# A change to a kernel

A Trainium2 kernel in Tile for eight cores. Each change is traced through the code before it is run; then its result is given, and at the end why.

## The inputs

From the reference program:

~~~python
kernel_name = 'mk_hybrid_d1_jaxref_r8_d919fb'
~~~

The reference program's inputs, by name, type and shape, before any split over the cores:

~~~text
L0_attn_a_x: bfloat16 [4, 1024, 128]
L0_attn_a_w_qkv: bfloat16 [384, 128]
L0_attn_a_w_fc: bfloat16 [128, 128]
L0_attn_a_b_fc: bfloat16 [128]
L0_attn_a_gamma: bfloat16 [128]
L0_attn_a_beta: bfloat16 [128]
L0_attn_b_Wq: bfloat16 [128, 1024]
L0_attn_b_Wk: bfloat16 [128, 512]
L0_attn_b_Wv: bfloat16 [128, 512]
L0_attn_b_Wo: bfloat16 [1024, 128]
L0_ffn_gate_w: bfloat16 [128, 8]
L0_ffn_w1: bfloat16 [8, 128, 512]
L0_ffn_w2: bfloat16 [8, 512, 128]
~~~

## The kernel

This version passes the check below. Lines that stand in the diff are not repeated here, as marked.

~~~python
import math
import ml_dtypes
import numpy as np
from concourse import bass, mybir
from concourse.kernels.custom_comms.operand import DstId, remote_transfer
from concourse.libnrt import PhysicalAddress, get_dma_mask_from_physical, logical_to_physical_core_id
F = mybir.ActivationFunctionType
A = mybir.AluOpType
X = mybir.AxisListType.X
f32 = mybir.dt.float32
bf = mybir.dt.bfloat16
i32 = mybir.dt.int32
POOL = mybir.EngineType.Pool
SP = mybir.EngineType.SP
ACT = mybir.EngineType.Activation
B, S, D = 4, 1024, 128
P = 128
NE = 8
HF = 512
# ... lines 20 to 27 stand in the diff
        "L0_attn_b_Wq": (None, "hbm"),
        "L0_attn_b_Wk": (None, "hbm"),
        "L0_attn_b_Wv": (None, "hbm"),
        "L0_attn_b_Wo": ("hbm", None),
    }
def _consts():
    t = np.arange(S, dtype=np.float32)
    inv = 1.0 / 10000.0 ** (np.arange(0, D, 2, dtype=np.float32) / D)
    fr = np.outer(t, inv)
    emb = np.concatenate((fr, fr), axis=-1)
    cos = np.cos(emb).T
# ... lines 39 to 56 stand in the diff
    def phys(r):
        return logical_to_physical_core_id(base + r, arm.node_id_4, trn_type="TRN2")
    return rank, phys
def _sends(arm, items, sem):
    rank, phys = _arm_core(arm)
    taken = 0
    out = []
    for target, src, dst, n in items:
        pd = phys(target)
        free = get_dma_mask_from_physical(arm.pa.phys, pd) & ~taken
        mine = [e for e in range(16) if free >> e & 1][:n]
        assert len(mine) == n, (arm, target)
        mask = sum(1 << e for e in mine)
        taken |= mask
        pa = PhysicalAddress.from_phys(pd)
        out.append(remote_transfer(dst_ids=[DstId(rid=pa.rid, pnc=pa.pnc)], dma_engine_mask=mask, remote_sem=sem.sem, src=src, dst=dst))
    return out
def kernel(tc, ins, outs):
    nc = tc.nc
# ... lines 76 to 255 stand in the diff
        V.tensor_copy(pT[:], pT_p[:])
# ... lines 257 to 374 stand in the diff
                    j = 2 * jj + w
                    q0 = 128 if diag and w == 1 else 0
                    T.matmul(s_p[:, w, :, q0:256], lhsT=kT[:, g, j * P:(j + 1) * P], rhs=qT[:, g, i, :, q0:256], start=True, stop=True)
                if not diag:
                    SC.activation(Pt[:, 2 * jj:2 * jj + 2].rearrange("p a b c -> p (a b c)"), s_p[:].rearrange("p a b c -> p (a b c)"), F.Exp, scale=SCALE)
                else:
                    SC.activation(Pt[:, 2 * jj].rearrange("p b c -> p (b c)"), s_p[:, 0].rearrange("p b c -> p (b c)"), F.Exp, scale=SCALE)
                    SC.activation(Pt[:, 2 * jj + 1, :, 128:256], s_p[:, 1, :, 128:256], F.Exp, scale=SCALE)
                    for w in range(2):
                        ap = Pt[:, 2 * jj + w, :, 128 * w:128 * w + 128]
                        G.affine_select(ap, ap, pattern=[[0, 2], [1, 128]], compare_op=A.is_ge, fill=0.0, base=0, channel_multiplier=-1)
            for hh in range(2):
                hd = 2 * g + hh
                o_p = pb.tile([P, 2, D + 1], f32, name="b")
                for s in range(2):
                    for j in range(nch):
                        T.matmul(o_p[:, s, :], lhsT=Pt[:, j, hh, s::2], rhs=Vt[:, j, hd, :], start=j == 0, stop=j == nch - 1)
                ri = wp.tile([P, 2], f32, name="ri", bufs=4)
                V.reciprocal(ri[:], o_p[:, :, D])
                for s in range(2):
                    if hd == 0:
                        V.tensor_scalar(att[:, i, s, :], o_p[:, s, 0:D], ri[:, s:s + 1], None, A.mult)
# ... lines 397 to 413 stand in the diff
        cc.remote_dma_fused(_sends(arm, [(0, x4[:], outbuf[:, rank], 8)], sem))
    for arm in tc.SwitchCoreId([POOL, SP, ACT], n=128):
        rank, _ = _arm_core(arm)
        if rank == 0:
            cc.wait_inc(sem, 64, acquire=[outbuf[:]])
            for b in range(4):
                eng = nc.sync if b % 2 == 0 else nc.scalar
                eng.dma_start(out=outs[0][b].rearrange("(r k p s) d -> p r k s d", r=2, k=2, s=2), in_=outbuf[:, 2 * b:2 * b + 2].rearrange("p r (k s) d -> p r k s d", s=2))
~~~

## The check

Each version is built for the chip and then run in the instruction-level simulator with its race detector on. The run must end, and the outputs must be finite and agree with the reference within bounds. A version can fail by a data race, a semaphore race, a deadlock, NaN or inf, wrong values, a read of memory that it has not written, or a refusal by the build. The simulator fills memory that was never written with NaN and refuses most reads of bytes that still belong to an earlier tile. Tile gives a tile its slot at its first write; tiles of one tag take their slots in the order in which the code first writes them, while other ready work may be reordered; a deadlock over slots is found when the kernel is built.

## Change 1, to the kernel above

~~~diff
--- before.py
+++ after.py
@@ -20,8 +20,8 @@
 CAP = 256
 EPS = 1e-5
 SCALE = 1.0 / math.sqrt(128.0)
-ROUNDS = 6
-RADIX = 17.0
+ROUNDS = 5
+RADIX = 16.0
 def input_shard_spec():
     return {
         "L0_attn_a_x": (("core_a", "core_b"), None, None),
@@ -39,18 +39,21 @@
     sin = np.sin(emb).T.copy()
     sin[:64] *= -1.0
     eye = np.eye(P, dtype=np.float32)
-    cb = np.concatenate([eye, cos, sin], axis=1).astype(ml_dtypes.bfloat16)
+    cen = eye - np.float32(1.0 / P)
     p = np.arange(P)
+    before = (p[:, None] < p[None, :]).astype(np.float32)
+    early = np.concatenate([eye, cen, before, np.ones((P, P), np.float32)], axis=1).astype(ml_dtypes.bfloat16)
+    trig = np.stack([cos.reshape(P, 2, 512), sin.reshape(P, 2, 512)], axis=2).reshape(P, 2 * S).astype(ml_dtypes.bfloat16)
     m32 = (np.arange(32)[None, :] // 16 == ((p % 32) // 16)[:, None]).astype(np.float32)
     jp1 = ((p % 16) + 1).astype(np.float32)[:, None]
     hot = (p[:, None] == 16 * np.arange(8)[None, :]).astype(np.float32)
-    cen = eye - np.float32(1.0 / P)
-    cf = np.concatenate([eye, m32, jp1, hot, cen], axis=1).astype(np.float32)
+    late = np.concatenate([eye, m32, jp1, hot], axis=1).astype(np.float32)
     rep = np.zeros((64, 8, P), np.float32)
     for c in range(8):
         for m in range(P):
             rep[c * 8 + m // 16, c, m] = 1.0
-    return cb, cf, rep.reshape(64, 8 * P)
+    second = np.stack([np.zeros(P), np.ones(P)]).astype(ml_dtypes.bfloat16)
+    return early, cen, trig, late, rep.reshape(64, 8 * P), second
 def _arm_core(arm):
     rank = arm.logical % 8
     base = arm.logical - rank
@@ -76,180 +79,198 @@
     with (
         tc.sbuf_pool(name="cst", bufs=1) as cp,
         tc.sbuf_pool(name="wk", bufs=1) as wp,
-        tc.psum_pool(name="pa", bufs=2) as pa,
-        tc.psum_pool(name="pb", bufs=4) as pb,
+        tc.psum_pool(name="pa", bufs=3) as pa,
+        tc.psum_pool(name="pb", bufs=2) as pb,
     ):
         p_all = [cp.tile([P, 2, 4, NE], f32, name=f"p_all{k}") for k in range(2)]
         xn2T = cp.tile([P, S], bf, name="xn2T")
         parts = cp.tile([P, 2, 4, D], bf, name="parts")
         outbuf = cp.tile([P, 8, 4, D], bf, name="outbuf")
-        with tc.collective(replica_groups=[list(range(8))], shared_outs=[p_all[0][:], p_all[1][:], xn2T[:], parts[:], outbuf[:]], sems=5) as cc:
+        with tc.collective(replica_groups=[list(range(8))], shared_outs=[p_all[0][:, 1], p_all[1][:, 1], xn2T[:], parts[:], outbuf[:]], sems=6) as cc:
             _body(tc, nc, ins, outs, cp, wp, pa, pb, p_all, xn2T, parts, outbuf, cc)
 def _body(tc, nc, ins, outs, cp, wp, pa, pb, p_all, xn2T, parts, outbuf, cc):
     V, G, SC, T = nc.vector, nc.gpsimd, nc.scalar, nc.tensor
     x = ins["L0_attn_a_x"]
-    def pair_exchange(idx, make, acquire):
+    def exchange(idx, make, inc, acquire):
         sem = cc.sems[idx]
         for arm in tc.SwitchCoreId([POOL], n=128):
             rank, _ = _arm_core(arm)
             cc.remote_dma_fused(_sends(arm, make(rank), sem))
-        cc.wait_inc(sem, 16, acquire=acquire)
-    xb = cp.tile([P, 4, 2, D], bf, name="xb")
-    nc.sync.dma_start(out=xb[:], in_=x[0].rearrange("(k p s) d -> p k s d", p=P, s=2))
-    cbn, cfn, repn = _consts()
-    cb = cp.tile([P, cbn.shape[1]], bf, name="cb")
-    cf = cp.tile([P, cfn.shape[1]], f32, name="cf")
-    wqkv = cp.tile([P, D], bf, name="wv_a")
+        cc.wait_inc(sem, inc, acquire=acquire, expected_ns=1500)
+    early_n, cen_n, trig_n, late_n, rep_n, second_n = _consts()
+    early_d = nc.inline_tensor(early_n, name="early_const")
+    trig_d = nc.inline_tensor(trig_n, name="trig_const")
+    late_d = nc.inline_tensor(late_n, name="late_const")
+    rep_d = nc.inline_tensor(rep_n, name="rep_const")
+    second_d = nc.inline_tensor(second_n, name="second_const")
+    xb = cp.tile([P, 8, D], bf, name="xb")
+    for k in range(2):
+        nc.sync.dma_start(out=xb[:, 4 * k:4 * k + 4], in_=x[0, 512 * k:512 * k + 512].rearrange("(k p s) d -> p k s d", p=P, s=2))
+    early = cp.tile([P, 4 * P], bf, name="early")
+    nc.scalar.dma_start(out=early[:], in_=early_d[:, :])
+    wva = cp.tile([P, D], bf, name="wva")
+    nc.scalar.dma_start(out=wva[:], in_=ins["L0_attn_a_w_qkv"][2 * D:3 * D, :])
     wfc = cp.tile([P, D], bf, name="wfc")
-    cf_d = nc.inline_tensor(cfn, name="cf_const")
-    cb_d = nc.inline_tensor(cbn, name="cb_const")
-    nc.scalar.dma_start(out=cf[:], in_=cf_d[:, :])
-    nc.scalar.dma_start(out=cb[:, :P], in_=cb_d[:, :P])
-    nc.scalar.dma_start(out=wqkv[:], in_=ins["L0_attn_a_w_qkv"][2 * D:3 * D, :])
     nc.scalar.dma_start(out=wfc[:], in_=ins["L0_attn_a_w_fc"][:, :])
-    vecs = cp.tile([P, 3, D], bf, name="vecs")
-    for k, n in enumerate(["L0_attn_a_b_fc", "L0_attn_a_gamma", "L0_attn_a_beta"]):
+    r = nc.sync.snap(nc.sync.partition_id() % 2)
+    xo = cp.tile([P, 4, D], bf, name="xo")
+    nc.sync.dma_start(out=xo[:], in_=x[0][bass.ds(r * 512, 512), :].rearrange("(k p s) d -> p k s d", p=P, s=2))
+    second = cp.tile([P, P], bf, name="second")
+    nc.sync.dma_start(out=second[:], in_=second_d[bass.ds(r, 1), :].broadcast_to([P, P]))
+    bcol = cp.tile([P, 1], bf, name="bcol")
+    nc.scalar.dma_start(out=bcol[:], in_=ins["L0_attn_a_b_fc"][:, None])
+    vecs = cp.tile([P, 2, D], bf, name="vecs")
+    for k, n in enumerate(["L0_attn_a_gamma", "L0_attn_a_beta"]):
         nc.scalar.dma_start(out=vecs[:, k, :], in_=ins[n][None, :].broadcast_to([P, D]))
-    r = nc.sync.snap(nc.sync.partition_id() % 2)
-    xo = cp.tile([P, 2, 2, D], bf, name="xo")
-    nc.sync.dma_start(out=xo[:], in_=x[0][bass.ds(r * 512, 512), :].rearrange("(k p s) d -> p k s d", p=P, s=2))
+    SC.preload_act_table_set("natural_log_exp_and_others")
+    late = cp.tile([P, P + 41], f32, name="late")
+    nc.sync.dma_start(out=late[:], in_=late_d[:, :])
     gate = cp.tile([P, NE], bf, name="gate")
     nc.sync.dma_start(out=gate[:], in_=ins["L0_ffn_gate_w"][:, :])
+    rep = cp.tile([64, 8, P], f32, name="rep")
+    nc.sync.dma_start(out=rep[:], in_=rep_d[:, :].rearrange("q (c m) -> q c m", c=8))
     w1 = cp.tile([P, NE, HF], bf, name="w1")
-    nc.sync.dma_start(out=w1[:], in_=ins["L0_ffn_w1"].rearrange("e d f -> d e f"))
     w2 = cp.tile([P, NE, 4, D], bf, name="w2")
-    nc.sync.dma_start(out=w2[:], in_=ins["L0_ffn_w2"].rearrange("e (p c) d -> p e c d", c=4))
-    wq = cp.tile([P, 4, D], bf, name="wq")
-    wk = cp.tile([P, 2, D], bf, name="wk")
+    for k in range(2):
+        es = slice(4 * k, 4 * k + 4)
+        nc.sync.dma_start(out=w1[:, es], in_=ins["L0_ffn_w1"][es].rearrange("e d f -> d e f"))
+        nc.sync.dma_start(out=w2[:, es], in_=ins["L0_ffn_w2"][es].rearrange("e (p c) d -> p e c d", c=4))
+    wq = cp.tile([P, 4, 2, D], bf, name="wq")
+    wk = cp.tile([P, 2, 2, D], bf, name="wk")
     wv = cp.tile([P, 2, D], bf, name="wv")
     wo = cp.tile([P, 4, D], bf, name="wo")
-    nc.scalar.dma_start(out=wq[:], in_=ins["L0_attn_b_Wq"].rearrange("i (h d) -> i h d", d=D))
-    nc.scalar.dma_start(out=wk[:], in_=ins["L0_attn_b_Wk"].rearrange("i (h d) -> i h d", d=D))
-    nc.scalar.dma_start(out=wv[:], in_=ins["L0_attn_b_Wv"].rearrange("i (h d) -> i h d", d=D))
-    nc.scalar.dma_start(out=wo[:], in_=ins["L0_attn_b_Wo"].rearrange("(h d) o -> d h o", d=D))
-    nc.scalar.dma_start(out=cb[:, P:], in_=cb_d[:, P:])
-    rep = cp.tile([64, 8, P], f32, name="rep")
-    nc.scalar.dma_start(out=rep[:], in_=nc.inline_tensor(repn, name="rep_const")[:, :].rearrange("q (c m) -> q c m", c=8))
-    identb = cb[:, 0:P]
-    cosT = cb[:, P:P + S]
-    sinT = cb[:, P + S:P + 2 * S]
-    identf = cf[:, 0:P]
-    m32 = cf[:, P:P + 32]
-    jp1 = cf[:, P + 32:P + 33]
-    hot = cf[:, P + 33:P + 41]
-    cen = cf[:, P + 41:2 * P + 41]
-    wfcT_p = pb.tile([P, P], bf, name="b")
-    T.transpose(wfcT_p[:], wfc[:], identb)
-    wfcT = cp.tile([P, P], bf, name="wfcT")
-    V.tensor_copy(wfcT[:], wfcT_p[:])
-    m_p = pb.tile([P, P], f32, name="b")
-    T.matmul(m_p[:], lhsT=wqkv[:], rhs=wfcT[:], start=True, stop=True)
-    m_s = cp.tile([P, P], f32, name="m_s")
-    V.tensor_copy(m_s[:], m_p[:])
-    mc_p = pb.tile([P, P], f32, name="b")
-    T.matmul(mc_p[:], lhsT=cen, rhs=m_s[:], start=True, stop=True)
-    mc = cp.tile([P, P], f32, name="mc")
-    V.tensor_copy(mc[:], mc_p[:])
-    def rsqrt(var, n, name, out):
-        ve = wp.tile([P, n], f32, name=name + "_ve")
-        V.tensor_scalar(ve[:], var, EPS, None, A.add)
-        yi = wp.tile([P, n], i32, name=name + "_yi")
-        V.tensor_scalar(yi[:], ve[:].bitcast(i32), 1, None, A.logical_shift_right)
-        y0 = wp.tile([P, n], i32, name=name + "_yb")
-        V.tensor_scalar(y0[:], yi[:], -1.0, float(0x5F3759DF), A.mult, A.add)
-        y = y0[:].bitcast(f32)
-        for it in range(3):
-            t = wp.tile([P, n], f32, name=f"{name}_t{it}")
-            V.tensor_tensor(t[:], y, y, A.mult)
-            u = wp.tile([P, n], f32, name=f"{name}_u{it}")
-            V.scalar_tensor_tensor(u[:], t[:], -0.5, ve[:], A.mult, A.mult)
-            if it == 2:
-                yn = out
-            else:
-                yt = wp.tile([P, n], f32, name=f"{name}_y{it}")
-                yn = yt[:]
-            V.scalar_tensor_tensor(yn, u[:], 1.5, y, A.add, A.mult)
-            y = yn
-    def ln_stats(chunks, name):
+    nc.sync.dma_start(out=wk[:, :, 0, :], in_=ins["L0_attn_b_Wk"].rearrange("i (h d) -> i h d", d=D))
+    nc.sync.dma_start(out=wq[:, :, 0, :], in_=ins["L0_attn_b_Wq"].rearrange("i (h d) -> i h d", d=D))
+    nc.sync.dma_start(out=wv[:], in_=ins["L0_attn_b_Wv"].rearrange("i (h d) -> i h d", d=D))
+    nc.sync.dma_start(out=wo[:], in_=ins["L0_attn_b_Wo"].rearrange("(h d) o -> d h o", d=D))
+    trig = cp.tile([P, 2, 2, 512], bf, name="trig")
+    nc.sync.dma_start(out=trig[:], in_=trig_d[:, :].rearrange("p (n c t) -> p n c t", n=2, c=2))
+    identb = early[:, 0:P]
+    cenb = early[:, P:2 * P]
+    before = early[:, 2 * P:3 * P]
+    ones = early[:, 3 * P:4 * P]
+    identf = late[:, 0:P]
+    m32 = late[:, P:P + 32]
+    jp1 = late[:, P + 32:P + 33]
+    hot = late[:, P + 33:P + 41]
+    eps = cp.tile([P, 1], f32, name="eps")
+    V.memset(eps[:], EPS)
+    def rsqrt(out, var, name, scale=1.0):
+        n = out.shape[1]
+        lg = wp.tile([P, n], f32, name=name + "_lg", bufs=2)
+        SC.activation(lg[:], var, F.Ln, bias=eps[:, 0:1], scale=scale)
+        SC.activation(out, lg[:], F.Exp, scale=-0.5)
+    def ln_stats(chunks, name, group=2):
         n = len(chunks)
         st = wp.tile([P, n, 6], f32, name=name + "_st")
         mv = wp.tile([P, n, 2], f32, name=name + "_mv")
-        for c, ap in enumerate(chunks):
-            V.bn_stats(st[:, c, :], ap)
-            V.bn_aggr(mv[:, c, :], st[:, c, :])
         rs = wp.tile([P, n], f32, name=name + "_rs")
-        rsqrt(mv[:, :, 1], n, name, rs[:])
+        for g0 in range(0, n, group):
+            for c in range(g0, g0 + group):
+                V.bn_stats(st[:, c, :], chunks[c])
+            for c in range(g0, g0 + group):
+                V.bn_aggr(mv[:, c, :], st[:, c, :])
+            rsqrt(rs[:, g0:g0 + group], mv[:, g0:g0 + group, 1], name)
         return mv, rs
-    _, rs8 = ln_stats([xb[:, k, s, :] for k in range(4) for s in range(2)], "l0")
-    rhl = wp.tile([P, 8, 2], bf, name="rhl")
-    V.tensor_copy(rhl[:, :, 0], rs8[:])
-    V.tensor_tensor(rhl[:, :, 1], rs8[:], rhl[:, :, 0], A.subtract)
-    a_p = pb.tile([P, 2], f32, name="b")
+    mv8, rs8 = ln_stats([xb[:, c, :] for c in range(8)], "l0", group=4)
+    cenf = cp.tile([P, P], f32, name="cenf")
+    G.tensor_copy(cenf[:], cenb)
+    wvf = cp.tile([P, D], f32, name="wvf")
+    G.tensor_copy(wvf[:], wva[:])
+    bcf = cp.tile([P, 1], f32, name="bcf")
+    G.tensor_copy(bcf[:], bcol[:])
+    wct_p = pb.tile([P, P], f32, name="b")
+    T.matmul(wct_p[:], lhsT=wfc[:], rhs=cenb, start=True, stop=True)
+    wct = cp.tile([P, P], f32, name="wct")
+    SC.copy(wct[:], wct_p[:])
+    m_p = pb.tile([P, P], f32, name="b")
+    T.matmul(m_p[:], lhsT=wvf[:], rhs=wct[:], start=True, stop=True)
+    m_s = cp.tile([P, P], f32, name="m_s")
+    SC.copy(m_s[:], m_p[:])
+    mc_p = pb.tile([P, P], f32, name="b")
+    T.matmul(mc_p[:], lhsT=cenf[:], rhs=m_s[:], start=True, stop=True)
+    mc = cp.tile([P, P], f32, name="mc")
+    SC.copy(mc[:], mc_p[:])
+    y_p = pa.tile([P, P], f32, name="a")
+    T.matmul(y_p[:], lhsT=bcf[:, 0:1].broadcast_to([P, P]), rhs=cenf[:], start=True, stop=False)
+    rhl = wp.tile([P, 2, 8], bf, name="rhl")
+    V.tensor_copy(rhl[:, 0], rs8[:])
+    V.tensor_tensor(rhl[:, 1], rs8[:], rhl[:, 0], A.subtract)
+    a_p = pb.tile([P, 1], f32, name="b")
     for c in range(8):
-        T.matmul(a_p[:], lhsT=xb[:, c // 2, c % 2, :], rhs=rhl[:, c, :], start=c == 0, stop=c == 7)
+        for w in range(2):
+            T.matmul(a_p[:], lhsT=xb[:, c, :], rhs=rhl[:, w, c:c + 1], start=c == 0 and w == 0, stop=c == 7 and w == 1)
     a_s = wp.tile([P, 1], f32, name="a_s")
-    V.reduce_sum(a_s[:], a_p[:], axis=X)
-    y_p = pb.tile([P, P], f32, name="b")
-    T.matmul(y_p[:], lhsT=a_s[:, 0:1].broadcast_to([P, P]), rhs=mc[:], start=True, stop=True)
-    ybc = wp.tile([P, P], f32, name="ybc")
-    V.tensor_tensor(ybc[:], y_p[:], vecs[:, 0, :], A.add)
-    xoc = [xo[:, c // 2, c % 2, :] for c in range(4)]
-    _, rso = ln_stats(xoc, "l0o")
+    V.tensor_copy(a_s[:], a_p[:])
+    T.matmul(y_p[:], lhsT=a_s[:, 0:1].broadcast_to([P, P]), rhs=mc[:], start=False, stop=True)
+    df = wp.tile([P, 2, 4], f32, name="df")
+    V.tensor_tensor(df[:, 0], rs8[:, 4:8], rs8[:, 0:4], A.subtract)
+    V.tensor_tensor(df[:, 1], mv8[:, 4:8, 0], mv8[:, 0:4, 0], A.subtract)
+    rso = wp.tile([P, 4], f32, name="rso")
+    V.scalar_tensor_tensor(rso[:], df[:, 0], second[:, 0:1], rs8[:, 0:4], A.mult, A.add)
+    muo = wp.tile([P, 4], f32, name="muo")
+    V.scalar_tensor_tensor(muo[:], df[:, 1], second[:, 0:1], mv8[:, 0:4, 0], A.mult, A.add)
+    xno = wp.tile([P, 4, D], f32, name="xno")
+    for c in range(4):
+        V.tensor_scalar(xno[:, c, :], xo[:, c, :], muo[:, c:c + 1], rso[:, c:c + 1], A.subtract, A.mult)
+    xbeta = cp.tile([P, 4, D], f32, name="xbeta")
+    G.tensor_tensor(xbeta[:], xo[:], vecs[:, 1:2, :].broadcast_to([P, 4, D]), A.add)
     h = wp.tile([P, 4, D], f32, name="h")
+    hsq = wp.tile([P, 4, D], bf, name="hsq")
+    hg = wp.tile([P, 4, D], f32, name="hg")
+    ss = wp.tile([P, 4], f32, name="ss")
+    rsh = wp.tile([P, 4], f32, name="rsh")
+    x1 = cp.tile([P, 4, D], f32, name="x1")
+    for g in range(2):
+        cs = slice(2 * g, 2 * g + 2)
+        V.tensor_tensor(h[:, cs], xno[:, cs], y_p[:].rearrange("p (o d) -> p o d", o=1).broadcast_to([P, 2, D]), A.add)
+        for c in (2 * g, 2 * g + 1):
+            SC.activation(hsq[:, c], h[:, c], F.Square, accum_out=ss[:, c:c + 1])
+        rsqrt(rsh[:, cs], ss[:, cs], "l1", scale=1.0 / D)
+    for g in range(2):
+        cs = slice(2 * g, 2 * g + 2)
+        V.tensor_tensor(hg[:, cs], h[:, cs], vecs[:, 0:1, :].broadcast_to([P, 2, D]), A.mult)
     for c in range(4):
-        V.scalar_tensor_tensor(h[:, c, :], xoc[c], rso[:, c:c + 1], ybc[:], A.mult, A.add)
-    mvh, rsh = ln_stats([h[:, c, :] for c in range(4)], "l1")
-    xbeta = cp.tile([P, 4, D], f32, name="xbeta")
-    G.tensor_tensor(xbeta[:], xo[:].rearrange("p k s d -> p (k s) d"), vecs[:, 2:3, :].broadcast_to([P, 4, D]), A.add)
-    hn = wp.tile([P, 4, D], f32, name="hn")
-    for c in range(4):
-        V.tensor_scalar(hn[:, c, :], h[:, c, :], mvh[:, c, 0:1], rsh[:, c:c + 1], A.subtract, A.mult)
-    hg = wp.tile([P, 4, D], f32, name="hg")
-    V.tensor_tensor(hg[:], hn[:], vecs[:, 1:2, :].broadcast_to([P, 4, D]), A.mult)
-    x1 = cp.tile([P, 4, D], f32, name="x1")
-    V.tensor_tensor(x1[:], hg[:], xbeta[:], A.add)
-    def ffn(xin, k, out):
+        V.scalar_tensor_tensor(x1[:, c, :], hg[:, c, :], rsh[:, c:c + 1], xbeta[:, c, :], A.mult, A.add)
+    gatef = cp.tile([P, NE], f32, name="gatef")
+    G.tensor_copy(gatef[:], gate[:])
+    def ffn(xin, k, emit, middle):
         mv, rs = ln_stats([xin[:, c, :] for c in range(4)], f"f{k}")
+        SC.preload_act_table_set("gelu_apprx_tanh_and_others")
         xn = wp.tile([P, 4, D], f32, name="xn")
-        tp = pb.tile([P, 4, P], f32, name="b")
-        for c in range(4):
-            V.tensor_scalar(xn[:, c, :], xin[:, c, :], mv[:, c, 0:1], rs[:, c:c + 1], A.subtract, A.mult)
-            T.transpose(tp[:, c, :], xn[:, c, :], identf)
         xT = wp.tile([P, 4, P], bf, name="xT")
-        SC.copy(xT[:], tp[:])
         xTf = wp.tile([P, 4, P], f32, name="xTf")
-        V.tensor_copy(xTf[:], tp[:])
         sc_p = pb.tile([P, 4, NE], f32, name="b")
-        for c in range(4):
-            T.matmul(sc_p[:, c, :], lhsT=xTf[:, c, :], rhs=gatef[:], start=True, stop=True)
+        tp = pa.tile([P, 2, 4, P], f32, name="a")
+        for g in range(2):
+            cs = slice(2 * g, 2 * g + 2)
+            for c in (2 * g, 2 * g + 1):
+                V.tensor_scalar(xn[:, c, :], xin[:, c, :], mv[:, c, 0:1], rs[:, c:c + 1], A.subtract, A.mult)
+                T.transpose(tp[:, g, c % 2, :], xn[:, c, :], identf)
+            SC.copy(xT[:, cs], tp[:, g, 0:2])
+            V.tensor_copy(xTf[:, cs], tp[:, g, 0:2])
+            for c in (2 * g, 2 * g + 1):
+                T.matmul(sc_p[:, c, :], lhsT=xTf[:, c, :], rhs=gatef[:], start=True, stop=True)
         mx = wp.tile([P, 4], f32, name="mx")
         V.tensor_reduce(mx[:], sc_p[:], axis=X, op=A.max)
         sm = wp.tile([P, 4, NE], f32, name="sm")
         V.tensor_tensor(sm[:], sc_p[:], mx[:].rearrange("p (c o) -> p c o", o=1).broadcast_to([P, 4, NE]), A.subtract)
+        th = wp.tile([P, 4, NE], f32, name="th")
+        SC.activation(th[:], sm[:], F.Tanh, scale=0.5)
+        den = wp.tile([P, 4, NE], f32, name="den")
+        V.tensor_scalar(den[:], th[:], -1.0, 1.0, A.mult, A.add)
+        rec = wp.tile([P, 4, NE], f32, name="rec")
+        V.reciprocal(rec[:], den[:])
         ex = wp.tile([P, 4, NE], f32, name="ex")
-        SC.activation(ex[:], sm[:], F.Exp)
+        V.scalar_tensor_tensor(ex[:].rearrange("p c e -> p (c e)"), th[:].rearrange("p c e -> p (c e)"), 1.0, rec[:].rearrange("p c e -> p (c e)"), A.add, A.mult)
         es = wp.tile([P, 4], f32, name="es")
         V.tensor_reduce(es[:], ex[:], axis=X, op=A.add)
         ei = wp.tile([P, 4], f32, name="ei")
         V.reciprocal(ei[:], es[:])
-        po = cp.tile([P, 4, NE], f32, name=f"po{k}")
-        V.tensor_tensor(po[:], ex[:], ei[:].rearrange("p (c o) -> p c o", o=1).broadcast_to([P, 4, NE]), A.mult)
         pall = p_all[k]
-        def items(rank):
-            other = rank ^ 1
-            return [(rank, po[:], pall[:, rank % 2], 8), (other, po[:], pall[:, rank % 2], 8)]
-        pair_exchange(k, items, [pall[:]])
-        hT = []
-        O = []
-        for e in range(NE):
-            ht = wp.tile([P, 4, 512], bf, name=f"hT{e}", bufs=1)
-            hT.append(ht)
-            for q in range(2):
-                ps = pa.tile([P, 2, 512], f32, name="a")
-                for w in range(2):
-                    fc = 2 * q + w
-                    T.matmul(ps[:, w, :], lhsT=w1[:, e, fc::4], rhs=xT[:].rearrange("p c t -> p (c t)"), start=True, stop=True)
-                SC.activation(ht[:, 2 * q:2 * q + 2, :], ps[:], F.Gelu_apprx_tanh)
+        po = pall[:, 0]
+        V.tensor_tensor(po, ex[:], ei[:].rearrange("p (c o) -> p c o", o=1).broadcast_to([P, 4, NE]), A.mult)
+        exchange(k, lambda rank: [(rank ^ 1, po, pall[:, 1], 8)], 8, [pall[:, 1]])
         pT_p = pb.tile([64, P], f32, name="b")
         T.transpose(pT_p[:], pall[:].rearrange("p r c e -> p (r c e)"), identf)
         pT = wp.tile([64, P], f32, name="pT")
@@ -257,118 +278,162 @@
         pbp = pa.tile([P, 8, P], f32, name="a")
         for c in range(8):
             T.matmul(pbp[:, c, :], lhsT=rep[:, c, :], rhs=pT[:], start=True, stop=True)
-        pbs = wp.tile([P, S], f32, name="pbs")
-        SC.copy(pbs[:], pbp[:].rearrange("p c t -> p (c t)"))
         lo = wp.tile([P, 1], f32, name="lo0")
-        V.memset(lo[:], 0.0)
-        base = wp.tile([P, 1], f32, name="base0")
-        V.tensor_scalar(base[:], jp1, 1.0 / RADIX, None, A.mult)
-        thr = base
+        G.memset(lo[:], 0.0)
+        thr = wp.tile([P, 1], f32, name="base0")
+        G.tensor_scalar(thr[:], jp1, 1.0 / RADIX, None, A.mult)
         for it in range(ROUNDS):
             step = RADIX ** -(it + 1)
             scr = wp.tile([P, S], bf, name="scr")
             cnt = wp.tile([P, 1], f32, name=f"cnt{it}")
-            V.tensor_scalar(scr[:], pbs[:], thr[:], 0.0, A.is_ge, A.add, accum_out=cnt[:])
+            V.tensor_scalar(scr[:], pbp[:].rearrange("p c t -> p (c t)"), thr[:], 0.0, A.is_ge, A.add, accum_out=cnt[:])
             cT = wp.tile([P, 32], f32, name=f"cT{it}")
-            c32 = wp.tile([P, 32], f32, name=f"c32{it}")
-            V.tensor_copy(c32[:], cnt[:].broadcast_to([P, 32]))
-            V.transpose(cT[:], c32[:])
+            V.transpose(cT[:], cnt[:].broadcast_to([P, 32]))
             sc2 = wp.tile([P, 32], f32, name=f"sc2{it}")
             nj = wp.tile([P, 1], f32, name=f"nj{it}")
             V.scalar_tensor_tensor(sc2[:], cT[:], float(CAP), m32, A.is_ge, A.mult, accum_out=nj[:])
-            lon = wp.tile([P, 1], f32, name=f"lo{it + 1}")
             if it + 1 < ROUNDS:
                 bs = wp.tile([P, 1], f32, name=f"bs{it}")
-                V.scalar_tensor_tensor(bs[:], jp1, step / RADIX, lo[:], A.mult, A.add)
+                G.scalar_tensor_tensor(bs[:], jp1, step / RADIX, lo[:], A.mult, A.add)
                 tn = wp.tile([P, 1], f32, name=f"thr{it}")
                 V.scalar_tensor_tensor(tn[:], nj[:], step, bs[:], A.mult, A.add)
                 thr = tn
-            V.scalar_tensor_tensor(lon[:], nj[:], step, lo[:], A.mult, A.add)
-            lo = lon
-        lo_p = pb.tile([P, NE], f32, name="b")
-        T.matmul(lo_p[:], lhsT=lo[:].broadcast_to([P, P]), rhs=hot, start=True, stop=True)
-        ge = wp.tile([P, 4, NE], f32, name="ge")
-        V.tensor_tensor(ge[:], po[:], lo_p[:].rearrange("p (o e) -> p o e", o=1).broadcast_to([P, 4, NE]), A.is_ge)
-        gm = wp.tile([P, 4, NE], f32, name="gm")
-        V.tensor_tensor(gm[:], ge[:], po[:], A.mult)
+                lon = wp.tile([P, 1], f32, name=f"lo{it + 1}")
+                G.scalar_tensor_tensor(lon[:], nj[:], step, lo[:], A.mult, A.add)
+                lo = lon
+            else:
+                lh = wp.tile([P, 2], f32, name="lh")
+                V.scalar_tensor_tensor(lh[:, 0:1], nj[:], step, lo[:], A.mult, A.add)
+                los = wp.tile([P, 1], f32, name="los")
+                G.tensor_scalar(los[:], lo[:], step, None, A.add)
+                V.scalar_tensor_tensor(lh[:, 1:2], nj[:], step, los[:], A.mult, A.add)
+        lo_p = pb.tile([P, 2, NE], f32, name="b")
+        for w in range(2):
+            T.matmul(lo_p[:, w, :], lhsT=lh[:, w:w + 1].broadcast_to([P, P]), rhs=hot, start=True, stop=True)
+        hi = wp.tile([P, 8, NE], bf, name="hi")
+        pflat = pall[:].rearrange("p r c e -> p (r c) e")
+        V.tensor_tensor(hi[:], pflat, lo_p[:, 1:2, :].broadcast_to([P, 8, NE]), A.is_ge)
+        ge = wp.tile([P, 8, NE], bf, name="ge")
+        V.tensor_tensor(ge[:], pflat, lo_p[:, 0:1, :].broadcast_to([P, 8, NE]), A.is_ge)
+        mid = wp.tile([P, 8, NE], bf, name="mid")
+        V.tensor_tensor(mid[:], ge[:], hi[:], A.subtract)
+        rank_p = pb.tile([P, 2, 2, NE], f32, name="b")
+        n_mm = [0]
+        def count(out, lhsT, rhs):
+            T.matmul(out, lhsT=lhsT, rhs=rhs, start=n_mm[0] == 0, stop=False, skip_group_check=True)
+            n_mm[0] += 1
+        for c in range(8):
+            count(rank_p[:].rearrange("p k s e -> p (k s) e"), ones, hi[:, c:c + 1, :].broadcast_to([P, 4, NE]))
+        for c in range(4, 8):
+            count(rank_p[:].rearrange("p k s e -> p (k s) e"), second[:], mid[:, c:c + 1, :].broadcast_to([P, 4, NE]))
+        for kk in range(2):
+            for s in range(2):
+                count(rank_p[:, kk], before, mid[:, 2 * kk + s:2 * kk + s + 1, :].broadcast_to([P, 2, NE]))
+                if kk == 0:
+                    count(rank_p[:, 1], ones, mid[:, s:s + 1, :].broadcast_to([P, 2, NE]))
+            count(rank_p[:, kk, 1, :], identb, mid[:, 2 * kk, :])
+        tie = wp.tile([P, 32], f32, name="tie")
+        V.scalar_tensor_tensor(tie[:], rank_p[:].rearrange("p k s e -> p (k s e)"), float(CAP), mid[:, 0:4].rearrange("p c e -> p (c e)"), A.is_lt, A.mult)
+        sel = wp.tile([P, 32], f32, name="sel")
+        V.tensor_tensor(sel[:], tie[:], hi[:, 0:4].rearrange("p c e -> p (c e)"), A.add)
+        gm = wp.tile([P, 4, NE], bf, name="gm")
+        V.tensor_tensor(gm[:].rearrange("p c e -> p (c e)"), sel[:], po.rearrange("p c e -> p (c e)"), A.mult)
+        dgs = []
+        for c in range(4):
+            dg = wp.tile([P, NE, P], bf, name=f"dg{c}")
+            V.tensor_tensor(dg[:], identb.rearrange("p (o t) -> p o t", o=1).broadcast_to([P, NE, P]), gm[:, c, :].rearrange("p (e o) -> p e o", o=1).broadcast_to([P, NE, P]), A.mult)
+            dgs.append(dg)
+        O = []
         for e in range(NE):
+            ht = wp.tile([P, 4, 512], bf, name="hT", bufs=3)
+            for q in range(2):
+                ps = pa.tile([P, 2, 512], f32, name="a")
+                for w in range(2):
+                    fc = 2 * q + w
+                    T.matmul(ps[:, w, :], lhsT=w1[:, e, fc::4], rhs=xT[:].rearrange("p c t -> p (c t)"), start=True, stop=True)
+                SC.activation(ht[:, 2 * q:2 * q + 2, :], ps[:], F.Gelu_apprx_tanh)
             o_p = pb.tile([P, 4, D], f32, name="b")
             for c in range(4):
                 for fc in range(4):
-                    T.matmul(o_p[:, c, :], lhsT=hT[e][:, fc, c * P:(c + 1) * P], rhs=w2[:, e, fc, :], start=fc == 0, stop=fc == 3)
-            o_s = wp.tile([P, 4, D], bf, name=f"o_s{e}", bufs=1)
-            SC.copy(o_s[:], o_p[:])
+                    T.matmul(o_p[:, c, :], lhsT=ht[:, fc, c * P:(c + 1) * P], rhs=w2[:, e, fc, :], start=fc == 0, stop=fc == 3)
+            o_s = wp.tile([P, 4, D], bf, name=f"o_s{e}")
+            if e in (1, 4, 6):
+                V.tensor_copy(o_s[:], o_p[:])
+            else:
+                SC.copy(o_s[:], o_p[:])
             O.append(o_s)
-        acc = pb.tile([P, 4, D], f32, name="b")
+            if e == 3:
+                middle()
+        acc = pa.tile([P, 2, 4, D], f32, name="a")
         for c in range(4):
             for e in range(NE):
-                dg = wp.tile([P, P], bf, name="dg", bufs=8)
-                V.tensor_scalar(dg[:], identb, gm[:, c, e:e + 1], None, A.mult)
-                T.matmul(acc[:, c, :], lhsT=dg[:], rhs=O[e][:, c, :], start=e == 0, stop=e == NE - 1)
-        V.tensor_tensor(out, xin, acc[:], A.add)
-    gatef = cp.tile([P, NE], f32, name="gatef")
-    G.tensor_copy(gatef[:], gate[:])
+                T.matmul(acc[:, c // 2, c % 2, :], lhsT=dgs[c][:, e, :], rhs=O[e][:, c, :], start=e == 0, stop=e == NE - 1)
+            emit(c, acc[:, c // 2, c % 2, :])
+    wvo = cp.tile([P, 4, D], bf, name="wvo")
+    Vt = cp.tile([P, 8, 4, D + 1], bf, name="Vt")
+    def attention_weights():
+        G.memset(Vt[:, :, :, D:D + 1], 1.0)
+        for w in (wk, wq):
+            G.tensor_copy(w[:, :, 1, 0:64], w[:, :, 0, 64:128])
+            G.tensor_copy(w[:, :, 1, 64:128], w[:, :, 0, 0:64])
+        wvT_p = pb.tile([P, 2, P], bf, name="b")
+        wvT = wp.tile([P, 2, P], bf, name="wvT")
+        for g in range(2):
+            T.transpose(wvT_p[:, g], wv[:, g, :], identb)
+        V.tensor_copy(wvT[:], wvT_p[:])
+        wvo_p = pb.tile([P, 4, D], f32, name="b")
+        for g in range(2):
+            T.matmul(wvo_p[:, 2 * g:2 * g + 2, :], lhsT=wvT[:, g], rhs=wo[:, 2 * g:2 * g + 2, :], start=True, stop=True)
+        V.tensor_copy(wvo[:], wvo_p[:])
     x2 = cp.tile([P, 4, D], f32, name="x2")
-    ffn(x1[:], 0, x2[:])
-    wkr = cp.tile([P, 2, D], bf, name="wkr")
-    wqr = cp.tile([P, 4, D], bf, name="wqr")
-    for dst, src in ((wkr, wk), (wqr, wq)):
-        G.tensor_copy(dst[:, :, 0:64], src[:, :, 64:128])
-        G.tensor_copy(dst[:, :, 64:128], src[:, :, 0:64])
-    wvo_p = pb.tile([P, 4, D], f32, name="b")
-    for g in range(2):
-        wvT_p = pb.tile([P, P], bf, name="b")
-        T.transpose(wvT_p[:], wv[:, g, :], identb)
-        wvT = wp.tile([P, P], bf, name="wvT", bufs=2)
-        V.tensor_copy(wvT[:], wvT_p[:])
-        T.matmul(wvo_p[:, 2 * g:2 * g + 2, :], lhsT=wvT[:], rhs=wo[:, 2 * g:2 * g + 2, :], start=True, stop=True)
-    wvo = cp.tile([P, 4, D], bf, name="wvo")
-    V.tensor_copy(wvo[:], wvo_p[:])
+    ffn(x1[:], 0, lambda c, acc: V.tensor_tensor(x2[:, c, :], x1[:, c, :], acc, A.add), attention_weights)
+    SC.preload_act_table_set("natural_log_exp_and_others")
     mv2, rs2 = ln_stats([x2[:, c, :] for c in range(4)], "l2")
     xn2 = wp.tile([P, 4, D], bf, name="xn2")
     tp2 = pb.tile([P, 4, P], bf, name="b")
-    for c in range(4):
-        V.tensor_scalar(xn2[:, c, :], x2[:, c, :], mv2[:, c, 0:1], rs2[:, c:c + 1], A.subtract, A.mult)
-        T.transpose(tp2[:, c, :], xn2[:, c, :], identb)
     xo2 = cp.tile([P, 2, P, 2], bf, name="xo2")
-    V.tensor_copy(xo2[:], tp2[:].rearrange("p (k s) t -> p k t s", s=2))
-    pair_exchange(2, lambda rank: [(rank, xo2[:].rearrange("p k t s -> p (k t s)"), xn2T[:, (rank % 2) * 512:(rank % 2) * 512 + 512], 8), (rank ^ 1, xo2[:].rearrange("p k t s -> p (k t s)"), xn2T[:, (rank % 2) * 512:(rank % 2) * 512 + 512], 8)], [xn2T[:]])
+    for g in range(2):
+        for c in (2 * g, 2 * g + 1):
+            V.tensor_scalar(xn2[:, c, :], x2[:, c, :], mv2[:, c, 0:1], rs2[:, c:c + 1], A.subtract, A.mult)
+            T.transpose(tp2[:, c, :], xn2[:, c, :], identb)
+        V.tensor_copy(xo2[:, g], tp2[:, 2 * g:2 * g + 2].rearrange("p s t -> p t s"))
+    def xn_items(rank):
+        src = xo2[:].rearrange("p k t s -> p (k t s)")
+        dst = xn2T[:, (rank % 2) * 512:(rank % 2) * 512 + 512]
+        return [(rank, src, dst, 8), (rank ^ 1, src, dst, 8)]
+    exchange(2, xn_items, 16, [xn2T[:]])
     kT = cp.tile([P, 2, S], bf, name="kT")
     qT = cp.tile([P, 2, 4, 2, 256], bf, name="qT")
-    def rope(wa, wb, n, out):
+    n_rope = [0]
+    def rope(w, n, out):
         ts = slice(512 * n, 512 * n + 512)
-        q_p = pb.tile([P, 512], f32, name="b")
-        T.matmul(q_p[:], lhsT=wa, rhs=xn2T[:, ts], start=True, stop=True)
-        r_p = pb.tile([P, 512], f32, name="b")
-        T.matmul(r_p[:], lhsT=wb, rhs=xn2T[:, ts], start=True, stop=True)
-        qs = wp.tile([P, 512], bf, name="qs", bufs=3)
+        q_p = pa.tile([P, 2, 512], f32, name="a")
+        for v in range(2):
+            T.matmul(q_p[:, v], lhsT=w[:, v], rhs=xn2T[:, ts], start=True, stop=True)
+        qs = wp.tile([P, 2, 512], bf, name="qs", bufs=3)
         SC.copy(qs[:], q_p[:])
-        rsb = wp.tile([P, 512], bf, name="rsb", bufs=3)
-        SC.copy(rsb[:], r_p[:])
-        t1 = wp.tile([P, 512], bf, name="t1", bufs=3)
-        V.tensor_tensor(t1[:], qs[:], cosT[:, ts], A.mult)
-        t2 = wp.tile([P, 512], bf, name="t2", bufs=3)
-        V.tensor_tensor(t2[:], rsb[:], sinT[:, ts], A.mult)
-        G.tensor_tensor(out, t1[:].rearrange("p (k t) -> p k t", k=2), t2[:].rearrange("p (k t) -> p k t", k=2), A.add)
-    Vt = cp.tile([P, 8, 4, D + 1], bf, name="Vt")
-    G.memset(Vt[:, :, :, D:D + 1], 1.0)
-    for n in range(2):
+        t = wp.tile([P, 2, 512], bf, name="t", bufs=4)
+        V.tensor_tensor(t[:], qs[:], trig[:, n], A.mult)
+        eng = G if n_rope[0] % 3 == 2 else V
+        n_rope[0] += 1
+        eng.tensor_tensor(out, t[:, 0].rearrange("p (k t) -> p k t", k=2), t[:, 1].rearrange("p (k t) -> p k t", k=2), A.add)
+    def project(n):
         for g in range(2):
-            rope(wk[:, g, :], wkr[:, g, :], n, kT[:, g, 512 * n:512 * n + 512].rearrange("p (k t) -> p k t", k=2))
-        for hh in range(4):
-            rope(wq[:, hh, :], wqr[:, hh, :], n, qT[:, hh // 2, 2 * n:2 * n + 2, hh % 2, :])
+            rope(wk[:, g], n, kT[:, g, 512 * n:512 * n + 512].rearrange("p (k t) -> p k t", k=2))
+            for hh in (2 * g, 2 * g + 1):
+                rope(wq[:, hh], n, qT[:, g, 2 * n:2 * n + 2, hh % 2, :])
         for j in range(4 * n, 4 * n + 4):
             v_p = pb.tile([P, 4, D], f32, name="b")
             T.matmul(v_p[:].rearrange("p h d -> p (h d)"), lhsT=xn2T[:, j * P:(j + 1) * P], rhs=wvo[:].rearrange("p h d -> p (h d)"), start=True, stop=True)
             V.tensor_copy(Vt[:, j, :, 0:D], v_p[:])
     att = cp.tile([P, 4, 2, D], f32, name="att")
     attb = cp.tile([P, 4, 2, D], bf, name="attb")
-    for i in (3, 1, 2, 0):
+    def block(i):
+        nch = 2 * i + 2
         for g in range(2):
-            nch = 2 * i + 2
             Pt = wp.tile([P, 8, 2, 256], bf, name="Pt", bufs=3)
             G.memset(Pt[:, 2 * i + 1, :, 0:128], 0.0)
-            for jj in range(i + 1):
+            for jj in range(i, -1, -1):
                 s_p = pa.tile([P, 2, 2, 256], f32, name="a")
                 diag = jj == i
                 for w in range(2):
@@ -397,17 +462,25 @@
                     else:
                         dst = attb if hd == 3 else att
                         V.scalar_tensor_tensor(dst[:, i, s, :], o_p[:, s, 0:D], ri[:, s:s + 1], att[:, i, s, :], A.mult, A.add)
+    project(0)
+    block(1)
+    project(1)
+    block(3)
+    block(2)
+    block(0)
     def part_items(rank):
         me = rank % 2
         flat = [attb[:, 2 * k:2 * k + 2].rearrange("p k s d -> p (k s) d") for k in range(2)]
         return [(rank, flat[me], parts[:, me], 8), (rank ^ 1, flat[1 - me], parts[:, me], 8)]
-    pair_exchange(3, part_items, [parts[:]])
+    exchange(3, part_items, 16, [parts[:]])
     x3 = cp.tile([P, 4, D], f32, name="x3")
     x3a = wp.tile([P, 4, D], f32, name="x3a")
-    V.tensor_tensor(x3a[:], parts[:, 0], parts[:, 1], A.add)
-    V.tensor_tensor(x3[:], x3a[:], x2[:], A.add)
+    for g in range(2):
+        cs = slice(2 * g, 2 * g + 2)
+        V.tensor_tensor(x3a[:, cs], parts[:, 0, cs], parts[:, 1, cs], A.add)
+        V.tensor_tensor(x3[:, cs], x3a[:, cs], x2[:, cs], A.add)
     x4 = cp.tile([P, 4, D], bf, name="x4")
-    ffn(x3[:], 1, x4[:])
+    ffn(x3[:], 1, lambda c, acc: V.tensor_tensor(x4[:, c, :], x3[:, c, :], acc, A.add), lambda: None)
     sem = cc.sems[4]
     for arm in tc.SwitchCoreId([POOL], n=128):
         rank, _ = _arm_core(arm)
~~~

### Trace

1. The hunks, in order.
   - Constants: ROUNDS 5, RADIX 16.
   - `_consts` returns six arrays.
   - Pools: `pa` 3 slots, `pb` 2. Of `p_all`, `shared_outs` holds only `p_all[k][:, 1]`. Six semaphores.
   - `_body` start: loads, tags `xb`, `xo`, `second`, `late`, `trig`; `rsqrt` by Ln and Exp; folded weights; `y_p` moves to tag "a".
   - `ffn`: one-item exchange, threshold search on PSUM, tie ranking in `rank_p`, experts after the search, `emit` and `middle`.
   - `rope`, `project`, `block`: pair tiles in tag "a", reversed `jj`, new block order.
   - Tail: sliced `x3`, second `ffn` call.

2. PSUM space. The largest "a" tiles are `[P, 2, 512]`, `[P, 8, P]`, `[P, 2, 2, 256]` and `[P, 2, 4, D]` in f32: 4096 B, two banks. Three slots take 6 banks. "b" tiles are at most `[P, 4, D]` f32, 2048 B, one bank; two slots take 2. The sum is 8 of 8, which fits.

3. Can two "b" slots deadlock? The first writes run `wct_p`, `m_p`, `mc_p`, `a_p`, each drained by one copy. In `ffn`: `sc_p` is freed after `sm`, `pT_p` after `pT`, `lo_p` after `hi` and `ge`. `rank_p` needs `mid`, which needs those reads, so `lo_p` does not wait on `rank_p`. Then come `o_p` for e = 0 to 3, `wvT_p`, `wvo_p`, and `o_p` for e = 4 to 7. `wvo_p` is first written after `wvT` is copied out of `wvT_p`. No tile waits for a later one of its tag.

4. And tag "a"? `y_p` is opened by the bias matmul (`stop=False`) and closed after `a_s`; nothing between them needs "a". `tp`, `pbp`, `ps`, `acc` follow. `pbp` lives through five rounds, and nothing in the rounds needs an "a" slot. `acc` is first written after all eight `o_s`, when the `ps` tiles have readers that depend on nothing later. No cycle forms.

5. New constants. `early` is 4·128 columns and its tile is `[P, 4 * P]`. `late` is 128 + 32 + 1 + 8 = 169 = P + 41. `trig` is (P, 2, 2, 512), 2048 columns, read as n, c, t; `trig[:, n]` is cos then sin for half n. 127/128 and −1/128 are exact in bf16, so `cenb` loses nothing.

6. Load shapes. `xb[:, 4 * k:4 * k + 4]` is [P, 4, D] while the source view is [P, 2, 2, D]; `xo` likewise. Counts agree, 512 elements per partition, and the flat order (k s) agrees. Would the builder refuse unlike ranks? The Trainium skill does not say, and no printed line settles it. It remains a risk; the bytes land where the later lines expect them.

7. Folded weights. `wct` = wfcᵀ·cen, `m_s` = wvaᵀ·wct, `mc` = cen·m_s. `y_p` gets b·cen with `start=True`, then a·mc with `start=False`. By the PSUM rule of the Trainium skill, the second adds where the first set bits; `a_p` and the others lie in other banks, so their first-matmul clear does not touch it. `xno` has zero mean, and `y_p` is centred, so the Square sum over D is the variance. Ln with bias EPS then Exp at −0.5 gives the inverse root.

8. Own-half statistics. With `second` = 0, `rso` = rs8[0:4]; with 1, it is rs8[4:8]. `xb` chunk 4·half + 2k + s matches `xo` chunk 2k + s. The scalar pointer is bf16 beside f32 tensors; the Trainium skill allows a pointer scalar its own dtype. The two pointers in `xno` are both f32.

9. Exchange counts. For k = 0, 1, one item with eight engines arrives: 8, and the wait is 8. Exchanges 2 and 3 receive two items: 16. `po` is `pall[:, 0]`, written by this core only, while the peer writes `pall[:, 1]`; the bytes are disjoint. The transpose reads both after `acquire=[pall[:, 1]]` and the local write. `sems[4]` still waits 64. The sixth semaphore is not used by any printed line.

10. Threshold search. Round 0: thresholds j/16, j = 1..16; `nj` counts those with at least 256 tokens. Round 2: step 16⁻³, thresholds lo + j·16⁻⁴. Round 4: step 16⁻⁵ = 2⁻²⁰; `lh` holds lo and lo + step. All are multiples of 2⁻²⁰ up to 1, exact in fp32. `V.transpose(cT[:], cnt[:].broadcast_to([P, 32]))` gives cT[p, f] = cnt of its 32-block, as before without the copy. GpSimd now runs `scalar_tensor_tensor`, on SBUF only; no PSUM operand reaches it.

11. Tie ranking. The first `count` has `start=True` over all 32 columns, so later partial writes add. `hi` over eight chunks is summed by `ones`. The peer's `mid` counts only where `second` is one. For kk = 0: `before` adds p' < p of both s, the identity adds s = 0 to s = 1. For kk = 1, `ones` adds both kk = 0 chunks. Token 256k + 2p + s is ordered exactly so. No matmul has `stop=True`, but the last-matmul flag has no effect by the skill's PSUM page, and `skip_group_check` is passed. Selection is then hi, or mid with rank < 256. A band of 2⁻²⁰ rarely holds two tokens whose order differs from the value order.

12. Softmax. (1 + tanh(s/2))/(1 − tanh(s/2)) is exp(s). With s ≤ 0 the denominator is at least 1, so no division by zero.

13. Experts. `dgs[c][:, e, :]` is identity times gm[c, e]; `acc` groups in one bank run in sequence, and c = 0 is complete before c = 1 clears bits. `emit` reads that bank while TensorE moves on; Tile serializes same-bank pairs of two engines. `hT` has 3 slots, each read by `o_p` of the same trip. `tp` halves are in the same position.

14. Attention. `block(1)` reads keys 0 to 511, Vt 0 to 3 and qT block 1, all from `project(0)`. `block(3)` follows `project(1)`. Reversed `jj` puts the diagonal first, writing the same `Pt` chunks; the masked 0:128 part still has its memset. `Vt` column D and `w[:, :, 1, :]` are written in `middle` of the first `ffn`, before any reader in the code.

15. Weighing. No race, deadlock or wrong index was found. What remains is builder acceptance: unlike DMA ranks, a zero-step transpose input, GpSimd `scalar_tensor_tensor`. The riskiest new access is the local write of `pall[:, 0]` beside the peer's write, closed by `acquire=[pall[:, 1]]` and the disjoint destination. The forecast is a pass, with a build refusal as the next likeliest end.

Verdict before the run: it passes the check (chance of passing: 72 in 100).

### Result

The version was refused by the build.

~~~text
ValueError: I-482: Engine Pool is invalid for TensorScalarPtr instruction. Must be DVE. A scalar_tensor_tensor runs only on the Vector engine (DVE), and the compiler refuses the program. Use nc.vector.scalar_tensor_tensor
~~~

## Trying a fix

Step 15 already listed GpSimd `scalar_tensor_tensor` as a build risk. The message's I-482 and TensorScalarPtr on Pool fit the change's two such calls, which write `bs` and `lon`. Both must move to `V`, the DVE; no other printed line issues this operation through `G` or `eng`.

~~~diff
--- before.py
+++ after.py
@@ -295,10 +295,10 @@
             if it + 1 < ROUNDS:
                 bs = wp.tile([P, 1], f32, name=f"bs{it}")
-                G.scalar_tensor_tensor(bs[:], jp1, step / RADIX, lo[:], A.mult, A.add)
+                V.scalar_tensor_tensor(bs[:], jp1, step / RADIX, lo[:], A.mult, A.add)
                 tn = wp.tile([P, 1], f32, name=f"thr{it}")
                 V.scalar_tensor_tensor(tn[:], nj[:], step, bs[:], A.mult, A.add)
                 thr = tn
                 lon = wp.tile([P, 1], f32, name=f"lo{it + 1}")
-                G.scalar_tensor_tensor(lon[:], nj[:], step, lo[:], A.mult, A.add)
+                V.scalar_tensor_tensor(lon[:], nj[:], step, lo[:], A.mult, A.add)
                 lo = lon
             else:
~~~

Both calls now use the engine that the message requires, with the same operands and arithmetic, and no tile, slot or semaphore count changes. The remaining `G.tensor_scalar` calls take immediates and are a different operation. The refusal may have hidden a later fault, most likely at `rank_p`, whose matmul group never has `stop=True`, or in the outputs' values. A pass is still the likelier end. Chance of passing: 77 in 100.

The patched version passed the check.

The run confirms that the build refused nothing beyond these two instructions, and that the outputs agree within bounds; the patched version was not run on a chip. The patch cures the fault. It gives up a small part of the change: the `bs` and `lon` steps go back from GpSimd to the Vector engine's queue. The two lines were patched together, so neither was tested alone. The unclosed `rank_p` group was no obstacle.

## Why change 1 failed

The rule that decides the case comes from the message: a `scalar_tensor_tensor` runs only on the Vector engine. Placing the operands in SBUF does not lift it. The kernel before the change met the rule because it issued both steps of the threshold search as `V.scalar_tensor_tensor`.

On a chip. The build refuses this version, so no program exists and nothing reaches a chip.

The trace in hindsight. Step 10 went wrong: "GpSimd now runs `scalar_tensor_tensor`, on SBUF only; no PSUM operand reaches it." It tested the operands' memory and took for granted that the engine has the instruction. Step 15 listed "GpSimd `scalar_tensor_tensor`" as a builder risk, but ranked it beside two others without testing it. The printed diff gave a warning, though no proof: the removed lines issue every `scalar_tensor_tensor` on `V`, and the two small GpSimd scalar steps elsewhere, for `thr` and `los`, are `G.tensor_scalar`. Step 10 also misstates one number: round 2 tests thresholds lo + j·16⁻³, and 16⁻⁴ is the spacing of the thresholds that it prepares for round 3. That slip has no part in the refusal.

Step 6 left open whether unlike DMA ranks are refused; the patched version keeps those loads, so they were not the obstacle. Step 15's zero-step transpose input is also kept there. Step 11's remark that a band of 2⁻²⁰ rarely matters was an estimate; the patched version keeps that selection, and its outputs agree within bounds.

To carry over. When a change moves an instruction to GpSimd, check that the instruction exists on that engine as well as that its operands are in SBUF. A `scalar_tensor_tensor` must stay on the Vector engine.
